# A change to a kernel

A Trainium2 kernel in raw Bass. Each change is traced through the code before it is run; then its result is given, and at the end why.

## The inputs

The reference program's inputs, by name, type and shape:

~~~text
x: float32 [32, 128, 128]
cond_256: float32 [32, 32]
L0_cond_Wq: float32 [128, 128]
L0_cond_Wk: float32 [128, 128]
L0_cond_Wv: float32 [128, 128]
L0_cond_Wo: float32 [128, 128]
L0_cond_g1w: float32 [128, 32]
L0_cond_g1b: float32 [128]
L0_cond_b1w: float32 [128, 32]
L0_cond_b1b: float32 [128]
L0_cond_g2w: float32 [128, 32]
L0_cond_g2b: float32 [128]
L0_cond_b2w: float32 [128, 32]
L0_cond_b2b: float32 [128]
L0_cond_gate_w: float32 [512, 128]
L0_cond_hid_w: float32 [512, 128]
L0_cond_out_w: float32 [128, 512]
~~~

## The kernel

This version passes the check below. Parts that the changes do not touch are left out, as marked.

~~~python
from contextlib import ExitStack
import concourse.bass as bass
from concourse import mybir
ALU = mybir.AluOpType
ACT = mybir.ActivationFunctionType
AX = mybir.AxisListType
F32 = mybir.dt.float32
F32R = mybir.dt.float32r
BF16 = mybir.dt.bfloat16
EPS = 1e-6
def bass_cond_transformer_block(
    nc: bass.Bass,
# ... lines 13 to 20 left out
):
    L, B, D = x.shape
    DT = cond.shape[0]
    H = 16
    DH = D // H
    HC = ffn_out_w.shape[1]
    NB = 4
    G = B // NB
    W = NB * L
    HALVES = 2
    HH = H // HALVES
    HQ = 4
    BEATS = 2 * NB
    BW = HALVES * HQ * L
    WIN = 2
    PB = NB // WIN
    PW = PB * L
    PIECES = WIN * HC
    VW = 32
    VROW = HH * VW + DH
    DEN = HALVES * DH
# ... lines 42 to 48 stand in the diff
    SHIFT = RAW_ROWS
    STK = 16 * 2 * len(Q_PART)
# ... lines 51 to 63 stand in the diff
            return ctx.enter_context(nc.sbuf_tensor(name, shape, dt))
        def bank(name, width=512):
            return ctx.enter_context(nc.psum_tensor(name, [128, width], F32))
        def sem(name):
            return ctx.enter_context(nc.semaphore(name))
# ... lines 69 to 71 left out
        attn_w_s = sb("attn_w_s", [D, 4, D])
        ffn_in_s = sb("ffn_in_s", [D, 2, HC * 128])
        ffn_out_s = sb("ffn_out_s", [128, HC, D])
        qk_hi = sb("qk_hi", [D, 2, D], F32R)
        qk_lo = sb("qk_lo", [D, 2, D], F32R)
        ffn_hi = sb("ffn_hi", [D, 2, HC * 128], F32R)
        ffn_lo = sb("ffn_lo", [D, 2, HC * 128], F32R)
# ... lines 79 to 96 stand in the diff
        ks = [sb(f"ks{u}", [128, HH, W], BF16) for u in range(NBUF)]
        va = [sb(f"va{u}", [L, NB, HALVES * VROW]) for u in range(NBUF)]
        nmax = [sb(f"nmax{u}", [L, 128]) for u in range(2)]
# ... lines 100 to 113 left out
        th = sb("th", [128, 2, PW])
        gated = sb("gated", [128, PW])
        hT = sb("hT", [128, PIECES, PW])
        resid = sb("resid", [L, 2, NB, D])
        score = bank("score", BW)
        raw = bank("raw", BW)
        pv = bank("pv")
        tok = bank("tok")
        ffn = bank("ffn")
        proj = bank("proj")
        s_x = [sem("s_xin0"), sem("s_xin1")]
        s_xrest = sem("s_xrest")
        s_modw, s_modb, s_attnw = sem("s_modw"), sem("s_modb"), sem("s_attnw")
        s_ffnin, s_ffnout = sem("s_ffnin"), sem("s_ffnout")
        s_stack = [sem(f"s_stack{u}") for u in range(NBUF)]
        s_shiftrow = [sem(f"s_shiftrow{u}") for u in range(NBUF)]
# ... lines 130 to 135 stand in the diff
        s_modp, s_mod, s_whi, s_wlo = sem("s_modp"), sem("s_mod"), sem("s_whi"), sem("s_wlo")
        s_sq1 = sem("s_sq1")
        s_ms1, s_inv1, s_xs1, s_xt1, s_xn1, s_hi1, s_lo1 = (sem("s_ms1"), sem("s_inv1"), sem("s_xs1"), sem("s_xt1"),
                                                            sem("s_xn1"), sem("s_hi1"), sem("s_lo1"))
        s_v, s_va = sem("s_v"), sem("s_va")
        s_q, s_qhi, s_qrest, s_qmid, s_qlo = sem("s_q"), sem("s_qhi"), sem("s_qrest"), sem("s_qmid"), sem("s_qlo")
        s_k, s_khi, s_krest, s_kmid, s_klo = sem("s_k"), sem("s_khi"), sem("s_krest"), sem("s_kmid"), sem("s_klo")
        s_raw, s_max, s_maxT, s_shi, s_slo = sem("s_raw"), sem("s_max"), sem("s_maxT"), sem("s_shi"), sem("s_slo")
        s_score, s_exp, s_pv, s_ot, s_tr2, s_rden = (sem("s_score"), sem("s_exp"), sem("s_pv"), sem("s_ot"),
                                                     sem("s_tr2"), sem("s_rden"))
        s_o, s_oTp, s_oT, s_wo, s_x1 = sem("s_o"), sem("s_oTp"), sem("s_oT"), sem("s_wo"), sem("s_x1")
        s_ms2, s_inv2, s_xs2, s_xt2, s_xn2, s_hi2, s_lo2 = (sem("s_ms2"), sem("s_inv2"), sem("s_xs2"), sem("s_xt2"),
                                                            sem("s_xn2"), sem("s_hi2"), sem("s_lo2"))
        s_up, s_tanh, s_gated, s_h, s_y, s_resid, s_fin = (sem("s_up"), sem("s_tanh"), sem("s_gated"), sem("s_h"),
                                                           sem("s_y"), sem("s_resid"), sem("s_fin"))
        def buf(g):
            return g % NBUF
        def stacked(g):
            return STK * (g // NBUF + 1)
        def shifted(g):
            return 32 * (g // NBUF + 1)
        def tile_rows(e, n):
            return slice(HALF_ROWS * e, HALF_ROWS * e + n)
        def batch_cols(t):
# ... lines 160 to 172 stand in the diff
            return bass.ds(g * W + w * PB * D, PB * D)
        block = ctx.enter_context(nc.Block())
        @block.sync
        def _(sp):
            def stack_rows(g, dst, parts, part_of, part, ready):
                sp.wait_ge(ready, g + 1)
# ... lines 179 to 185 stand in the diff
                             shift[:, i, :]).then_inc(s_shiftrow[buf(g)], 16)
            def store(g, w):
                sp.wait_ge(s_fin, WIN * g + w + 1)
                sp.dma_start(out.rearrange("l b d -> l (b d)")[:, window_cols(g, w)],
                             x_s[:, window_cols(g, w)]).then_inc(s_out, 16)
            def stack(g):
                if g >= NBUF:
                    sp.wait_ge(s_score, BEATS * (g - NBUF + 1))
                else:
                    sp.wait_ge(s_zeroq[g], 1)
                    sp.wait_ge(s_zerok[g], 1)
                    sp.wait_ge(s_ones, 1)
                    for i in range(2):
                        sp.dma_start(ks[g][SHIFT + i::HALF_ROWS, :, :].rearrange("p h w -> p (h w)"),
                                     ones[:]).then_inc(s_onerows[g], 16)
                stack_rows(g, ks, kp, K_PART, 0, s_khi)
# ... lines 202 to 208 stand in the diff
            sp.dma_start(mod_b_s[:], mod_b).then_inc(s_modb, 16)
            sp.dma_start(attn_w_s[:], attn_w).then_inc(s_attnw, 16)
            sp.dma_start(x_s[:, W:2 * W], x_cols[:, W:2 * W]).then_inc(s_x[1], 16)
# ... lines 212 to 224 stand in the diff
        def _(pe):
            def split_product(dst, w_hi, w_lo, v_hi, v_lo):
# ... lines 227 to 270 stand in the diff
            def b_maxT(g):
                pe.wait_ge(s_max, BEATS * (g + 1))
                if g == 0:
                    pe.wait_ge(s_nmax0, 2)
                pe.transpose(pv[:, 3 * L:4 * L], nmax[g % 2][:], ident[:]).then_inc(s_maxT, 1)
            def c_score(g, t):
                if t == 0:
                    pe.wait_ge(s_shiftrow[buf(g)], shifted(g))
                    if g < NBUF:
                        pe.wait_ge(s_onerows[g], 32)
                if t % 2 == 0:
                    pe.wait_ge(s_xn1, min(NB * (g + 3) + 2 + t // 2, NB * G))
                if BEATS * g + t > 0:
# ... lines 284 to 291 left out
            def c_pv(g, t, T):
# ... lines 293 to 299 left out
                for e in range(HALVES):
                    for j in range(HQ):
                        at = e * HH * VW + (HQ * (t % 2) + j) * VW
                        mm = pe.matmul(pv[VW * j:VW * j + VW, (t % 2) * L:(t % 2 + 1) * L],
                                       va[buf(g)][:, t // 2, at:at + VW], p_s[:, (BEATS * g + t) % PBUF, pair_cols(e, j)],
                                       start=(e == 0), stop=(e == HALVES - 1))
                mm.then_inc(s_pv, 1)
            def c_tr2(g, i):
# ... lines 308 to 310 left out
                for r in range(2):
                    mm = pe.transpose(tok[:, r * L:(r + 1) * L], ot_s[:, i % 2, r * L:(r + 1) * L], ident[:])
                mm.then_inc(s_tr2, 1)
            def c_tro(g, i):
                pe.wait_ge(s_o, NB * g + i + 1)
                pe.transpose(tok[:, 2 * L:3 * L], o_s[:], ident[:]).then_inc(s_oTp, 1)
            def c_wo(g, i):
                pe.wait_ge(s_oT, NB * g + i + 1)
# ... lines 319 to 324 stand in the diff
            def d_gate_up(g, p):
                w, ch = divmod(p, HC)
                if g == 0 and p == 0:
# ... lines 328 to 345 stand in the diff
                        pe.wait_ge(s_fin, WIN * g + 1)
                pe.wait_ge(s_h, PIECES * g + HC * w + 2 * half + 2)
                for ch in (2 * half, 2 * half + 1):
                    for b in range(PB):
                        mm = pe.matmul(proj[:, b * D:(b + 1) * D], hT[:, HC * w + ch, b * L:(b + 1) * L],
                                       ffn_out_s[:, ch, :], start=(ch == 0 and b == 0), stop=(ch == HC - 1),
                                       skip_group_check=True)
                mm.then_inc(s_y, 1)
            pe.wait_ge(s_modw, 32)
            for i in range(4):
                mm = pe.matmul(tok[:, i * B:(i + 1) * B], mod_w_s[:, i, :], cond_s[:], start=True, stop=True)
# ... lines 357 to 387 stand in the diff
                for g, i in due(T, TR2, NB, 2):
                    c_tr2(g, i)
        @block.scalar
        def _(act):
            def a_mean(g):
                act.wait_ge(s_xrest, 16)
                act.wait_ge(s_inv1, g)
                for b in range(NB):
                    act.activation(sqx[:, b, :], x_s[:, bass.ds(g * W + b * D, D)], ACT.Square, scale=float(D) ** -0.5,
# ... lines 397 to 406 stand in the diff
                act.wait_ge(s_v, g + 1)
                if g < NBUF:
                    act.wait_ge(s_va0[g], 3)
                else:
                    act.wait_ge(s_pv, BEATS * (g - NBUF + 1))
# ... lines 412 to 425 stand in the diff
                if n >= PBUF:
                    act.wait_ge(s_pv, n - PBUF + 1)
                act.activation(p_s[:, n % PBUF, :], score[:], ACT.Exp, scale=SCALE).then_inc(s_exp, 1)
            def c_ot(g, i):
                act.wait_ge(s_pv, BEATS * g + 2 * i + 2)
                if NB * g + i >= 2:
                    act.wait_ge(s_tr2, NB * g + i - 1)
                act.activation(ot_s[:, i % 2, :], pv[:, 0:2 * L], ACT.Copy).then_inc(s_ot, 1)
            def c_oT(g, i):
# ... lines 435 to 437 left out
                act.activation(oT_s[:], tok[:, 2 * L:3 * L], ACT.Copy).then_inc(s_oT, 1)
            def d_norm(g, i):
# ... lines 440 to 442 left out
                act.activation(xn2[:, i, :], pv[:, 2 * L:3 * L], ACT.Identity,
                               scale=mod[:, 2, bass.ds(g * NB + i, 1)],
                               bias=mod[:, 3, bass.ds(g * NB + i, 1)]).then_inc(s_xn2, 1)
            def d_tanh(g, p):
                n = PIECES * g + p
                if n == 0:
                    act.wait_ge(s_table, 1)
# ... lines 450 to 456 stand in the diff
            act.activation(th[:, 0, 0:NB], mhalf[:], ACT.Exp).then_inc(s_table, 1)
            act.wait_ge(s_modp, 1)
            act.wait_ge(s_modb, 16)
            for i in range(4):
# ... lines 461 to 492 stand in the diff
                dve.wait_ge(s_x[g], 16)
                dve.wait_ge(s_inv1, g)
                for b in range(NB):
                    xb = x_s[:, bass.ds(g * W + b * D, D)]
                    dve.scalar_tensor_tensor(out=sqx[:, b, :], in0=xb, scalar=1.0 / D, in1=xb,
                                             op0=ALU.mult, op1=ALU.mult, accum_out=sq1[:, b:b + 1]).then_inc(s_sq1, 1)
            def a_hi(g, n):
                dve.wait_ge(s_xn1, NB * g + 2 * n + 2)
                if n == 0 and g > 0:
# ... lines 502 to 513 stand in the diff
                    if g == 0:
                        dve.wait_ge(s_nmax0, 2)
                    if g >= 2:
# ... lines 517 to 523 stand in the diff
                if g > 0:
                    dve.wait_ge(s_shiftrow[buf(g - 1)], shifted(g - 1))
                dve.tensor_copy(shift[:, 0, :], pv[0:H * NB, 3 * L:4 * L]).then_inc(s_shi, 1)
                dve.wait_ge(s_shi, g + 1)
                dve.tensor_tensor(shift[:, 1, :], pv[0:H * NB, 3 * L:4 * L], shift[:, 0, :],
                                  ALU.subtract).then_inc(s_slo, 1)
            def c_norm(g, i):
                n = NB * g + i
                dve.wait_ge(s_tr2, n + 1)
                heads = tok[:, 0:2 * L].rearrange("l (q v) -> l q v", v=VW)
                dve.reciprocal(rden[:].rearrange("l (q e) -> l q e", e=HALVES),
                               heads[:, :, DEN:DEN + HALVES]).then_inc(s_rden, 1)
# ... lines 536 to 554 left out
            def d_hi(g, i):
                dve.wait_ge(s_xn2, NB * g + i + 1)
                if g > 0:
                    dve.wait_ge(s_up, PIECES * (g - 1) + HC * (i // PB + 1))
                    dve.wait_ge(s_lo2, NB * (g - 1) + i + 1)
                dve.tensor_copy(xn2_hi[:, i, :], xn2[:, i, :]).then_inc(s_hi2, 1)
            def d_hidden(g, p):
                n = PIECES * g + p
                w, ch = divmod(p, HC)
# ... lines 564 to 575 stand in the diff
                dve.wait_ge(s_resid, WIN * g + w + 1)
# ... lines 577 to 625 stand in the diff
        def _(pool):
            def a_inv(g):
                pool.wait_ge(s_sq1, NB * (g + 1))
                pool.tensor_scalar(ms1[:], sq1[:], EPS, None, ALU.add).then_inc(s_ms1, 1)
                pool.wait_ge(s_ms1, g + 1)
                if g > 0:
                    pool.wait_ge(s_xs1, g)
# ... lines 633 to 654 stand in the diff
                if n > 0:
                    pool.wait_ge(s_xs2, n)
                pool.tensor_tensor(inv2[:, i:i + 1], ms2[:, i:i + 1], mhalf[:, 0:1], ALU.pow).then_inc(s_inv2, 1)
            def d_scale(g, i):
# ... lines 659 to 661 left out
                pool.tensor_tensor(xs2[:, i, :], x1[:, i, :], inv2[:, i:i + 1].to_broadcast([L, D]),
                                   ALU.mult).then_inc(s_xs2, 1)
            def d_lo(g, i):
                pool.wait_ge(s_hi2, NB * g + i + 1)
                if g > 0:
                    pool.wait_ge(s_up, PIECES * (g - 1) + HC * (i // PB + 1))
                pool.tensor_tensor(xn2_lo[:, i, :], xn2[:, i, :], xn2_hi[:, i, :].bitcast(F32),
                                   ALU.subtract).then_inc(s_lo2, 1)
            def d_resid(g, w):
                pool.wait_ge(s_x1, NB * g + PB * (w + 1))
                if g > 1:
                    pool.wait_ge(s_fin, WIN * (g - 2) + w + 1)
                pool.tensor_tensor(resid[:, g % 2, PB * w:PB * (w + 1), :], x1[:, PB * w:PB * (w + 1), :],
                                   x_s[:, window_cols(g, w)].rearrange("l (b d) -> l b d", b=PB),
# ... lines 676 to 687 stand in the diff
            zero_keys(0)
            pool.wait_ge(s_mhalf, 1)
            a_inv(0)
# ... lines 691 to 722 stand in the diff
           L0_cond_b1b, L0_cond_g2w, L0_cond_g2b, L0_cond_b2w, L0_cond_b2b, L0_cond_gate_w, L0_cond_hid_w,
           L0_cond_out_w):
# ... lines 725 to 727 left out
    heads, dim = 16, 128
    x, cond = np.asarray(x), np.asarray(cond_256)
    wq, wk, wv, wo = (np.asarray(w) for w in (L0_cond_Wq, L0_cond_Wk, L0_cond_Wv, L0_cond_Wo))
    def half_dim_head(w):
        return w.reshape(2, heads // 2, dim // heads, dim).transpose(0, 2, 1, 3).reshape(dim, dim)
    def pair_rows(w):
        return w.reshape(2, 2, heads // 4, dim // heads, dim).transpose(1, 2, 0, 3, 4).reshape(dim, dim)
# ... lines 735 to 747 left out
    batch, length, _ = x.shape
# ... lines 749 to 752 left out
~~~

## The check

Each version is built for the chip and then run in the instruction-level simulator with its race detector on. The run must end, and the outputs must be finite and agree with the reference within bounds. A version can fail by a data race, a semaphore race, a deadlock, NaN or inf, wrong values, a read of memory that it has not written, or a refusal by the build. The simulator fills memory that was never written with NaN and refuses most reads of bytes that still belong to an earlier tile.

## Change 1, to the kernel above

~~~diff
--- before.py
+++ after.py
@@ -42,7 +42,7 @@
     PARTS = 3
     Q_PART = [0, 0, 0, 1, 1, 2]
     K_PART = [0, 1, 2, 0, 1, 0]
-    NBUF = 4
+    NBUF = 3
     PBUF = 3
     HALF_ROWS = 64
     RAW_ROWS = 62
@@ -51,13 +51,14 @@
     SCALE = float(DH) ** -0.5
     assert D == 128 and L == 128 and W == 512 and B % (2 * NB) == 0 and H * DH == D and HC == 4
     MEAN, XT1, HI1 = -28, -27, -20
-    VALUE, KEY, QUERY = -19, -19, -18
+    VALUE, KEY, QUERY = -11, -19, -18
     STACK = -17
     RAW, MAXT = -11, -3
     PV = 1
     OT, TR2, NORM, TRO, WO, X1, INV2, XT2, HI2, RESID = 2, 2, 2, 3, 3, 4, 5, 6, 7, 6
     FFN, OUT, FINAL = 10, 15, 17
-    FIRST, LAST = MEAN, BEATS * (G - 1) + FINAL + HC
+    LAST = BEATS * (G - 1) + FINAL + HC
+    SPREAD = BEATS * (G - 1) + MAXT + 1 - FFN
     ctx = ExitStack()
     with ctx:
         def sb(name, shape, dt=F32):
@@ -79,18 +80,19 @@
         mod = sb("mod", [D, 4, B])
         ident = sb("ident", [128, 128])
         mhalf = sb("mhalf", [128, NB])
+        zero = sb("zero", [128, 1])
         ones = sb("ones", [H * NB, L], BF16)
         x_s = sb("x_s", [L, B * D])
         sqx = sb("sqx", [L, NB, D])
         sq1 = sb("sq1", [L, NB])
         ms1 = sb("ms1", [L, NB])
         inv1 = sb("inv1", [L, NB])
-        xs1 = sb("xs1", [L, NB, D])
-        xn1 = sb("xn1", [D, 2, NB, L])
+        xs1 = sb("xs1", [L, 2, NB, D])
+        xn1 = sb("xn1", [D, 3, NB, L])
         xn1_hi = sb("xn1_hi", [D, W], F32R)
         xn1_lo = sb("xn1_lo", [D, W], F32R)
-        qp = sb("qp", [D, PARTS, W], BF16)
-        kp = sb("kp", [D, PARTS, W], BF16)
+        qp = sb("qp", [D, 2, PARTS, W], BF16)
+        kp = sb("kp", [D, 2, PARTS, W], BF16)
         q_rest = sb("q_rest", [D, W])
         k_rest = sb("k_rest", [D, W])
         qs = [sb(f"qs{u}", [128, HH, W], BF16) for u in range(NBUF)]
@@ -130,6 +132,7 @@
         s_out = sem("s_out")
         s_ident0, s_ident, s_mhalf, s_nmax0, s_ones, s_table = (sem("s_ident0"), sem("s_ident"), sem("s_mhalf"),
                                                                 sem("s_nmax0"), sem("s_ones"), sem("s_table"))
+        s_zero = sem("s_zero")
         s_va0 = [sem(f"s_va0{u}") for u in range(NBUF)]
         s_onerows = [sem(f"s_onerows{u}") for u in range(NBUF)]
         s_zeroq, s_zerok = [sem(f"s_zeroq{u}") for u in range(NBUF)], [sem(f"s_zerok{u}") for u in range(NBUF)]
@@ -160,13 +163,26 @@
             return slice((t // 2) * L, (t // 2) * L + L)
         def pair_cols(e, j):
             return slice((e * HQ + j) * L, (e * HQ + j + 1) * L)
-        def due(T, first, n=1, every=1):
+        def due(T, first, n=1, every=1, since=0, floor=None):
             out = []
-            for i in range(n):
-                g, off = divmod(T - first - every * i, BEATS)
-                if off == 0 and 0 <= g < G:
-                    out.append((g, i))
+            for g in range(since, G):
+                for i in range(n):
+                    at = BEATS * g + first + every * i
+                    if T == (at if floor is None else max(at, floor)):
+                        out.append((g, i))
             return out
+        def early(g, b):
+            return g == 2 or (g == 3 and b < 2)
+        def xt1_dst(g, b):
+            return tok[:, 0:L] if early(g, b) else score[:, (b % 2) * 512:(b % 2) * 512 + L]
+        def raw_dst(g, t):
+            return score if g == 0 and t % 2 else raw
+        def key_dst(g):
+            return ffn if g == 1 else proj
+        def query_dst(g):
+            return ffn if g == 0 else proj
+        def ffn_dst(n):
+            return ffn[:] if n < SPREAD else (raw[:, 0:512], raw[:, 512:1024], ffn[:])[(n - SPREAD) % 3]
         def scores_in(T):
             return T if 0 <= T < BEATS * G else None
         def window_cols(g, w):
@@ -179,7 +195,7 @@
                 for r in range(len(part_of)):
                     if part_of[r] == part:
                         sp.dma_start(dst[buf(g)][r::DH, :, :].rearrange("p h w -> p (h w)"),
-                                     parts[:, part, :]).then_inc(s_stack[buf(g)], 16)
+                                     parts[:, g % 2, part, :]).then_inc(s_stack[buf(g)], 16)
             def shift_row(g, i, ready):
                 sp.wait_ge(ready, g + 1)
                 sp.dma_start(qs[buf(g)][SHIFT + i::HALF_ROWS, :, :].rearrange("p h w -> p (h w)"),
@@ -202,7 +218,8 @@
                 stack_rows(g, qs, qp, Q_PART, 0, s_qhi)
                 stack_rows(g, ks, kp, K_PART, 1, s_kmid)
                 stack_rows(g, ks, kp, K_PART, 2, s_klo)
-                stack_rows(g, qs, qp, Q_PART, 1, s_qmid)
+                if g > 0:
+                    stack_rows(g, qs, qp, Q_PART, 1, s_qmid)
                 stack_rows(g, qs, qp, Q_PART, 2, s_qlo)
             x_cols = x.rearrange("l b d -> l (b d)")
             sp.dma_start(x_s[:, 0:W], x_cols[:, 0:W]).then_inc(s_x[0], 16)
@@ -212,13 +229,17 @@
             sp.dma_start(ffn_in_s[:], ffn_in_w).then_inc(s_ffnin, 16)
             sp.dma_start(ffn_out_s[:], ffn_out_w).then_inc(s_ffnout, 16)
             sp.dma_start(x_s[:, 2 * W:], x_cols[:, 2 * W:]).then_inc(s_xrest, 16)
-            for T in range(FIRST, LAST + 1):
+            stack(0)
+            stack(1)
+            shift_row(0, 0, s_shi)
+            shift_row(0, 1, s_slo)
+            for T in range(LAST + 1):
                 for g, w in due(T, FINAL, WIN, HC):
                     store(g, w)
-                for g, _ in due(T, MAXT):
+                for g, _ in due(T, MAXT, since=1):
                     shift_row(g, 0, s_shi)
                     shift_row(g, 1, s_slo)
-                for g, _ in due(T, STACK):
+                for g, _ in due(T, STACK, since=2, floor=QUERY + 2 * BEATS + 5):
                     stack(g)
             sp.wait_ge(s_out, 16 * WIN * G)
         @block.tensor
@@ -227,44 +248,59 @@
                 pe.matmul(dst, w_hi, v_hi, start=True, stop=False)
                 pe.matmul(dst, w_hi, v_lo, start=False, stop=False)
                 return pe.matmul(dst, w_lo, v_hi, start=False, stop=True)
-            def a_transpose(g, b, T):
+            def a_transpose(g, b, T=None):
                 pe.wait_ge(s_xs1, g + 1)
-                if scores_in(T) is not None:
-                    pe.wait_ge(s_exp, T + 1)
+                if T is not None:
+                    if scores_in(T) is not None:
+                        pe.wait_ge(s_exp, T + 1)
+                elif early(g, b):
+                    pe.wait_ge(s_xn1, NB * g + b)
                 elif NB * g + b > 1:
                     pe.wait_ge(s_xn1, NB * g + b - 1)
-                at = (b % 2) * 512
-                pe.transpose(score[:, at:at + L], xs1[:, b, :], ident[:]).then_inc(s_xt1, 1)
+                pe.transpose(xt1_dst(g, b), xs1[:, g % 2, b, :], ident[:]).then_inc(s_xt1, 1)
             def a_values(g):
                 pe.wait_ge(s_xn1, NB * (g + 1))
-                if g > NBUF:
-                    pe.wait_ge(s_fin, WIN * (g - NBUF))
-                if g > 0:
-                    pe.wait_ge(s_qrest, g)
+                if g == 0:
+                    pe.wait_ge(s_attnw, 16)
+                    pe.wait_ge(s_krest, 1)
                 else:
-                    pe.wait_ge(s_attnw, 16)
+                    pe.wait_ge(s_qrest, max(g + 1, 3))
+                if g > 3:
+                    pe.wait_ge(s_fin, WIN * (g - 3))
                 for b in range(NB):
-                    mm = pe.matmul(proj[:, b * L:(b + 1) * L], xn1[:, g % 2, b, :], attn_w_s[:, 2, :],
+                    mm = pe.matmul(proj[:, b * L:(b + 1) * L], xn1[:, g % 3, b, :], attn_w_s[:, 2, :],
                                    start=True, stop=True)
                 mm.then_inc(s_v, 1)
             def a_key(g):
-                pe.wait_ge(s_va, g + 1)
                 pe.wait_ge(s_lo1, 2 * (g + 1))
                 if g == 0:
                     pe.wait_ge(s_wlo, 1)
-                split_product(proj[:], qk_hi[:, 1, :], qk_lo[:, 1, :], xn1_hi[:], xn1_lo[:]).then_inc(s_k, 1)
+                elif g == 1:
+                    pe.wait_ge(s_qrest, 1)
+                else:
+                    pe.wait_ge(s_qrest, g)
+                    pe.wait_ge(s_va, g if g > 2 else 1)
+                split_product(key_dst(g)[:], qk_hi[:, 1, :], qk_lo[:, 1, :], xn1_hi[:], xn1_lo[:]).then_inc(s_k, 1)
             def a_query(g):
-                pe.wait_ge(s_krest, g + 1)
-                split_product(proj[:], qk_hi[:, 0, :], qk_lo[:, 0, :], xn1_hi[:], xn1_lo[:]).then_inc(s_q, 1)
+                if g == 1:
+                    pe.wait_ge(s_va, 1)
+                elif g > 1:
+                    pe.wait_ge(s_krest, g + 1)
+                split_product(query_dst(g)[:], qk_hi[:, 0, :], qk_lo[:, 0, :], xn1_hi[:], xn1_lo[:]).then_inc(s_q, 1)
             def b_raw(g, t):
                 if t == 0:
                     pe.wait_ge(s_stack[buf(g)], stacked(g))
-                if BEATS * g + t > 0:
+                if g == 0:
+                    if t == 1:
+                        pe.wait_ge(s_xn1, 2 * NB)
+                    if t >= 2:
+                        pe.wait_ge(s_max, t - 1)
+                else:
                     pe.wait_ge(s_max, BEATS * g + t)
                 for j in range(HQ):
                     for e in range(HALVES):
                         h8 = HQ * (t % 2) + j
-                        mm = pe.matmul(raw[:, pair_cols(e, j)],
+                        mm = pe.matmul(raw_dst(g, t)[:, pair_cols(e, j)],
                                        qs[buf(g)][tile_rows(e, RAW_ROWS), h8, batch_cols(t)],
                                        ks[buf(g)][tile_rows(e, RAW_ROWS), h8, batch_cols(t)], start=True, stop=True)
                 mm.then_inc(s_raw, 1)
@@ -319,6 +355,8 @@
                 pe.matmul(tok[:, 3 * L:4 * L], oT_s[:], attn_w_s[:, 3, :], start=True, stop=True).then_inc(s_wo, 1)
             def d_xt2(g, i, T):
                 pe.wait_ge(s_xs2, NB * g + i + 1)
+                if g == G - 1 and i > 0:
+                    pe.wait_ge(s_xn2, NB * g + i)
                 for f, n in due(T, OT, NB, 2):
                     pe.wait_ge(s_ot, NB * f + n + 1)
                 pe.transpose(pv[:, 2 * L:3 * L], xs2[:, i, :], ident[:]).then_inc(s_xt2, 1)
@@ -328,18 +366,24 @@
                     pe.wait_ge(s_wlo, 2)
                 if ch == 0:
                     pe.wait_ge(s_lo2, NB * g + PB * (w + 1))
-                if PIECES * g + p > 0:
-                    pe.wait_ge(s_h, PIECES * g + p)
+                n = PIECES * g + p
+                if 0 < n < SPREAD:
+                    pe.wait_ge(s_h, n)
+                elif SPREAD <= n < SPREAD + 2:
+                    pe.wait_ge(s_max, BEATS * G)
+                elif n >= SPREAD + 2:
+                    pe.wait_ge(s_h, n - 2)
                 cs = slice(ch * 128, ch * 128 + 128)
                 hi, lo = (x[:, PB * w:PB * (w + 1), :].rearrange("d b l -> d (b l)") for x in (xn2_hi, xn2_lo))
-                split_product(ffn[:, 0:PW], ffn_hi[:, 0, cs], ffn_lo[:, 0, cs], hi, lo)
-                split_product(ffn[:, PW:2 * PW], ffn_hi[:, 1, cs], ffn_lo[:, 1, cs], hi, lo).then_inc(s_up, 1)
+                split_product(ffn_dst(n)[:, 0:PW], ffn_hi[:, 0, cs], ffn_lo[:, 0, cs], hi, lo)
+                split_product(ffn_dst(n)[:, PW:2 * PW], ffn_hi[:, 1, cs], ffn_lo[:, 1, cs], hi, lo).then_inc(s_up, 1)
             def d_out(g, w, half):
                 if g == 0 and w == 0 and half == 0:
                     pe.wait_ge(s_ffnout, 16)
                 if half == 0:
                     if w == 0:
-                        pe.wait_ge(s_qrest, min(g + NBUF + 1, G))
+                        pe.wait_ge(s_qrest, min(g + 5, G))
+                        pe.wait_ge(s_va, min(g + 4, G))
                         if g > 0:
                             pe.wait_ge(s_fin, WIN * g)
                     else:
@@ -357,31 +401,51 @@
             mm.then_inc(s_modp, 1)
             pe.wait_ge(s_mod, 4)
             pe.wait_ge(s_ident, 1)
-            for T in range(FIRST, LAST + 1):
+            for b in range(NB):
+                a_transpose(0, b)
+            a_key(0)
+            a_query(0)
+            for b in range(NB):
+                a_transpose(1, b)
+            a_values(0)
+            a_key(1)
+            a_query(1)
+            for t in range(BEATS):
+                b_raw(0, t)
+                if t >= HQ:
+                    a_transpose(2, t - HQ)
+            b_maxT(0)
+            for t in range(3):
+                b_raw(1, t)
+                if t < 2:
+                    a_transpose(3, t)
+            for T in range(LAST + 1):
                 for g, t in due(T, 0, BEATS):
                     c_score(g, t)
-                for g, t in due(T, RAW, BEATS):
-                    b_raw(g, t)
+                for g, t in due(T, RAW, BEATS, since=1):
+                    if BEATS * g + RAW + t >= 0:
+                        b_raw(g, t)
                 for g, t in due(T, PV, BEATS):
                     c_pv(g, t, T)
                 for g, p in due(T, FFN, PIECES):
                     d_gate_up(g, p)
                 for g, i in due(T, TRO, NB, 2):
                     c_tro(g, i)
-                for g, _ in due(T, VALUE):
+                for g, _ in due(T, VALUE, since=1, floor=QUERY + 2 * BEATS + 5):
                     a_values(g)
-                for g, _ in due(T, MAXT):
+                for g, _ in due(T, MAXT, since=1):
                     b_maxT(g)
-                for g, b in due(T, XT1, NB, 2):
-                    a_transpose(g, b, T)
+                for g, b in due(T, XT1, NB, 2, since=3):
+                    if not early(g, b):
+                        a_transpose(g, b, T)
                 for w in range(WIN):
                     for g, half in due(T, OUT + HC * w, 2):
                         d_out(g, w, half)
                 for g, i in due(T, WO, NB, 2):
                     c_wo(g, i)
-                for g, _ in due(T, KEY):
+                for g, _ in due(T, KEY, since=2, floor=KEY + 2 * BEATS + 4):
                     a_key(g)
-                for g, _ in due(T, QUERY):
+                for g, _ in due(T, QUERY, since=2, floor=QUERY + 2 * BEATS + 4):
                     a_query(g)
                 for g, i in due(T, XT2, NB, 2):
                     d_xt2(g, i, T)
@@ -397,10 +461,10 @@
                                    accum_out=sq1[:, b:b + 1]).then_inc(s_sq1, 1)
             def a_norm(g, b):
                 act.wait_ge(s_xt1, NB * g + b + 1)
-                if b == 0 and g >= 2:
-                    act.wait_ge(s_v, g - 1)
-                    act.wait_ge(s_lo1, 2 * (g - 1))
-                act.activation(xn1[:, g % 2, b, :], score[:, (b % 2) * 512:(b % 2) * 512 + L], ACT.Identity,
+                if b == 0 and g >= 3:
+                    act.wait_ge(s_v, g - 2)
+                    act.wait_ge(s_lo1, 2 * (g - 2))
+                act.activation(xn1[:, g % 3, b, :], xt1_dst(g, b), ACT.Identity,
                                scale=mod[:, 0, bass.ds(g * NB + b, 1)],
                                bias=mod[:, 1, bass.ds(g * NB + b, 1)]).then_inc(s_xn1, 1)
             def a_values(g):
@@ -412,14 +476,14 @@
                 heads = va[buf(g)][:].rearrange("l b (e q) -> l (b e) q", e=HALVES)[:, :, 0:HH * VW]
                 act.activation(heads.rearrange("l n (h v) -> l n h v", v=VW)[:, :, :, 0:DH],
                                proj[:].rearrange("l (n h d) -> l n h d", h=HH, d=DH), ACT.Copy).then_inc(s_va, 1)
-            def a_high(g, ready, dst, done):
+            def a_high(g, ready, src, dst, done):
                 act.wait_ge(ready, g + 1)
-                if g > 0:
-                    act.wait_ge(s_stack[buf(g - 1)], stacked(g - 1))
-                act.activation(dst[:, 0, :], proj[:], ACT.Copy).then_inc(done, 1)
+                if g > 1:
+                    act.wait_ge(s_stack[buf(g - 2)], stacked(g - 2))
+                act.activation(dst[:, g % 2, 0, :], src[:], ACT.Copy).then_inc(done, 1)
             def a_middle(g, ready, rest, dst, done):
                 act.wait_ge(ready, g + 1)
-                act.activation(dst[:, 1, :], rest[:], ACT.Copy).then_inc(done, 1)
+                act.activation(dst[:, g % 2, 1, :], rest[:], ACT.Copy).then_inc(done, 1)
             def c_exp(g, t):
                 n = BEATS * g + t
                 act.wait_ge(s_score, n + 1)
@@ -450,7 +514,16 @@
                 act.wait_ge(s_up, n + 1)
                 if n >= 2:
                     act.wait_ge(s_gated, n - 1)
-                act.activation(th[:, p % 2, :], ffn[:, 0:PW], ACT.Tanh, scale=0.5).then_inc(s_tanh, 1)
+                act.activation(th[:, p % 2, :], ffn_dst(n)[:, 0:PW], ACT.Tanh, scale=0.5).then_inc(s_tanh, 1)
+            def zero_fill(dst, done):
+                act.activation(dst, zero[:].to_broadcast([128, dst.shape[1]]), ACT.Copy).then_inc(done, 1)
+            def stack_middle_queries():
+                act.wait_ge(s_qmid, 1)
+                act.wait_ge(s_zeroq[0], 1)
+                for r in range(len(Q_PART)):
+                    if Q_PART[r] == 1:
+                        act.dma_start(qs[0][r::DH, :, :].rearrange("p h w -> p (h w)"),
+                                      qp[:, 0, 1, :]).then_inc(s_stack[0], 16)
             act.dma_start(mod_w_s[:], mod_w).then_inc(s_modw, 16)
             act.dma_start(cond_s[:], cond).then_inc(s_modw, 16)
             act.wait_ge(s_mhalf, 1)
@@ -461,32 +534,57 @@
                 act.activation(mod[:, i, :], tok[:, i * B:(i + 1) * B], ACT.Identity,
                                bias=mod_b_s[:, i:i + 1]).then_inc(s_mod, 1)
             act.wait_ge(s_mod, 4)
-            for T in range(FIRST, LAST + 1):
+            for b in range(NB):
+                a_norm(0, b)
+            a_high(0, s_k, key_dst(0), kp, s_khi)
+            a_high(0, s_q, query_dst(0), qp, s_qhi)
+            a_middle(0, s_krest, k_rest, kp, s_kmid)
+            a_middle(0, s_qrest, q_rest, qp, s_qmid)
+            stack_middle_queries()
+            for b in range(NB):
+                a_norm(1, b)
+            a_values(0)
+            a_high(1, s_k, key_dst(1), kp, s_khi)
+            a_high(1, s_q, query_dst(1), qp, s_qhi)
+            a_middle(1, s_krest, k_rest, kp, s_kmid)
+            a_middle(1, s_qrest, q_rest, qp, s_qmid)
+            a_mean(2)
+            act.wait_ge(s_zero, 1)
+            zero_fill(qs[2][:].rearrange("d h w -> d (h w)").bitcast(F32), s_zeroq[2])
+            zero_fill(ks[2][:].rearrange("d h w -> d (h w)").bitcast(F32), s_zerok[2])
+            for b in range(NB):
+                a_norm(2, b)
+            a_mean(3)
+            zero_fill(va[1][:].rearrange("l b v -> l (b v)"), s_va0[1])
+            zero_fill(va[2][:].rearrange("l b v -> l (b v)"), s_va0[2])
+            for b in range(2):
+                a_norm(3, b)
+            for T in range(LAST + 1):
                 for g, t in due(T, 0, BEATS):
                     c_exp(g, t)
                 for g, i in due(T, OT, NB, 2):
                     c_ot(g, i)
-                for g, _ in due(T, MEAN):
-                    if g >= 2:
-                        a_mean(g)
+                for g, _ in due(T, MEAN, since=4):
+                    a_mean(g)
                 for g, p in due(T, FFN, PIECES):
                     d_tanh(g, p)
                 for g, i in due(T, TRO, NB, 2):
                     c_oT(g, i)
                 for g, i in due(T, XT2, NB, 2):
                     d_norm(g, i)
-                for g, _ in due(T, VALUE):
+                for g, _ in due(T, VALUE, since=1, floor=QUERY + 2 * BEATS + 5):
                     a_values(g)
-                for g, b in due(T, XT1, NB, 2):
-                    a_norm(g, b)
-                for g, _ in due(T, QUERY):
-                    a_high(g, s_q, qp, s_qhi)
-                for g, _ in due(T, KEY + 1):
+                for g, b in due(T, XT1, NB, 2, since=3):
+                    if not early(g, b):
+                        a_norm(g, b)
+                for g, _ in due(T, QUERY, since=2, floor=QUERY + 2 * BEATS + 4):
+                    a_high(g, s_q, query_dst(g), qp, s_qhi)
+                for g, _ in due(T, KEY + 1, since=2, floor=KEY + 2 * BEATS + 5):
                     a_middle(g, s_krest, k_rest, kp, s_kmid)
-                for g, _ in due(T, QUERY + 1):
+                for g, _ in due(T, QUERY + 1, since=2, floor=QUERY + 2 * BEATS + 5):
                     a_middle(g, s_qrest, q_rest, qp, s_qmid)
-                for g, _ in due(T, KEY):
-                    a_high(g, s_k, kp, s_khi)
+                for g, _ in due(T, KEY, since=2, floor=KEY + 2 * BEATS + 4):
+                    a_high(g, s_k, key_dst(g), kp, s_khi)
         @block.vector
         def _(dve):
             def a_mean(g):
@@ -502,12 +600,15 @@
                     dve.wait_ge(s_q, g)
                     dve.wait_ge(s_lo1, 2 * g)
                 dve.tensor_copy(xn1_hi[:, 2 * n * L:2 * (n + 1) * L],
-                                xn1[:, g % 2, 2 * n:2 * n + 2, :].rearrange("d b l -> d (b l)")).then_inc(s_hi1, 1)
-            def a_rest(g, parts, rest, high, lowest, done):
+                                xn1[:, g % 3, 2 * n:2 * n + 2, :].rearrange("d b l -> d (b l)")).then_inc(s_hi1, 1)
+            def a_rest(g, src, parts, rest, high, lowest, done):
                 dve.wait_ge(high, g + 1)
                 if g > 0:
                     dve.wait_ge(lowest, g)
-                dve.tensor_tensor(rest[:], proj[:], parts[:, 0, :], ALU.subtract).then_inc(done, 1)
+                dve.tensor_tensor(rest[:], src[:], parts[:, g % 2, 0, :], ALU.subtract).then_inc(done, 1)
+            def lowest_queries():
+                dve.wait_ge(s_qmid, 1)
+                dve.tensor_tensor(qp[:, 0, 2, :], q_rest[:], qp[:, 0, 1, :], ALU.subtract).then_inc(s_qlo, 1)
             def b_max(g, t):
                 dve.wait_ge(s_raw, BEATS * g + t + 1)
                 if t == 0:
@@ -517,7 +618,7 @@
                         dve.wait_ge(s_maxT, g - 1)
                 heads = nmax[g % 2][:, 0:H * NB].rearrange("l (e q j b) -> l e q j b", e=HALVES, q=2, j=HQ)
                 dve.tensor_reduce(heads[:, :, t % 2, :, t // 2],
-                                  raw[:].rearrange("l (e j m) -> l e j m", e=HALVES, j=HQ),
+                                  raw_dst(g, t)[:].rearrange("l (e j m) -> l e j m", e=HALVES, j=HQ),
                                   AX.X, ALU.max, negate=True).then_inc(s_max, 1)
             def b_shift(g):
                 dve.wait_ge(s_maxT, g + 1)
@@ -564,12 +665,12 @@
                 dve.wait_ge(s_tanh, n + 1)
                 if n > 0:
                     dve.wait_ge(s_h, n)
-                dve.scalar_tensor_tensor(out=gated[:], in0=th[:, p % 2, :], scalar=1.0, in1=ffn[:, 0:PW],
+                dve.scalar_tensor_tensor(out=gated[:], in0=th[:, p % 2, :], scalar=1.0, in1=ffn_dst(n)[:, 0:PW],
                                          op0=ALU.add, op1=ALU.mult).then_inc(s_gated, 1)
                 dve.wait_ge(s_gated, n + 1)
                 if g > 0:
                     dve.wait_ge(s_y, 2 * WIN * (g - 1) + 2 * w + ch // 2 + 1)
-                dve.scalar_tensor_tensor(out=hT[:, p, :], in0=gated[:], scalar=0.5, in1=ffn[:, PW:2 * PW],
+                dve.scalar_tensor_tensor(out=hT[:, p, :], in0=gated[:], scalar=0.5, in1=ffn_dst(n)[:, PW:2 * PW],
                                          op0=ALU.mult, op1=ALU.mult).then_inc(s_h, 1)
             def d_final(g, w):
                 dve.wait_ge(s_y, 2 * WIN * g + 2 * w + 2)
@@ -577,49 +678,56 @@
                 dve.tensor_tensor(x_s[:, window_cols(g, w)], proj[:, 0:PB * D],
                                   resid[:, g % 2, PB * w:PB * (w + 1), :].rearrange("l b d -> l (b d)"),
                                   ALU.add).then_inc(s_fin, 1)
-            def zero_stack(u):
+            def zero_queries(u):
                 dve.memset(qs[u][:].bitcast(F32), 0.0).then_inc(s_zeroq[u], 1)
-            def surround_values(u):
-                dve.memset(va[u][:], 0.0).then_inc(s_va0[u], 1)
-                dve.wait_ge(s_va0[u], 1)
-                for e in range(HALVES):
-                    heads = va[u][:, :, e * HH * VW:(e + 1) * HH * VW].rearrange("l b (h v) -> l b h v", v=VW)
-                    dve.memset(heads[:, :, :, DEN + e:DEN + e + 1], 1.0).then_inc(s_va0[u], 1)
             dve.memset(ones[:], 1.0).then_inc(s_ones, 1)
-            zero_stack(0)
+            zero_queries(0)
             a_mean(0)
             dve.wait_ge(s_attnw, 16)
             dve.tensor_copy(qk_hi[:], attn_w_s[:, 0:2, :]).then_inc(s_whi, 1)
-            surround_values(0)
             a_mean(1)
-            for T in range(FIRST, LAST + 1):
+            dve.memset(va[0][:], 0.0).then_inc(s_va0[0], 1)
+            a_hi(0, 0)
+            a_hi(0, 1)
+            zero_queries(1)
+            a_rest(0, key_dst(0), kp, k_rest, s_khi, s_klo, s_krest)
+            a_rest(0, query_dst(0), qp, q_rest, s_qhi, s_qlo, s_qrest)
+            lowest_queries()
+            a_hi(1, 0)
+            a_hi(1, 1)
+            a_rest(1, key_dst(1), kp, k_rest, s_khi, s_klo, s_krest)
+            a_rest(1, query_dst(1), qp, q_rest, s_qhi, s_qlo, s_qrest)
+            for t in range(BEATS):
+                b_max(0, t)
+            b_shift(0)
+            a_hi(2, 0)
+            a_hi(2, 1)
+            for t in range(3):
+                b_max(1, t)
+            for T in range(LAST + 1):
                 for g, w in due(T, FINAL, WIN, HC):
                     d_final(g, w)
                 for g, i in due(T, X1, NB, 2):
                     c_x1(g, i)
                 for g, i in due(T, HI2, NB, 2):
                     d_hi(g, i)
-                for g, _ in due(T, KEY + 1):
-                    a_rest(g, kp, k_rest, s_khi, s_klo, s_krest)
-                for g, _ in due(T, QUERY + 1):
-                    a_rest(g, qp, q_rest, s_qhi, s_qlo, s_qrest)
-                    if g == 0:
-                        zero_stack(1)
-                        surround_values(1)
-                        dve.wait_ge(s_ffnin, 16)
-                        dve.tensor_copy(ffn_hi[:], ffn_in_s[:]).then_inc(s_whi, 1)
-                    if g == 1:
-                        surround_values(2)
-                        surround_values(3)
-                for g, t in due(T, RAW, BEATS):
-                    b_max(g, t)
-                for g, _ in due(T, MAXT):
+                for g, _ in due(T, KEY + 1, since=2, floor=KEY + 2 * BEATS + 5):
+                    a_rest(g, key_dst(g), kp, k_rest, s_khi, s_klo, s_krest)
+                for g, _ in due(T, QUERY + 1, since=2, floor=QUERY + 2 * BEATS + 5):
+                    a_rest(g, query_dst(g), qp, q_rest, s_qhi, s_qlo, s_qrest)
+                for g, t in due(T, RAW, BEATS, since=1):
+                    if BEATS * g + RAW + t >= 0:
+                        b_max(g, t)
+                for g, _ in due(T, MAXT, since=1):
                     b_shift(g)
+                if T == HQ:
+                    dve.wait_ge(s_ffnin, 16)
+                    dve.tensor_copy(ffn_hi[:], ffn_in_s[:]).then_inc(s_whi, 1)
                 for g, p in due(T, FFN, PIECES):
                     d_hidden(g, p)
                 for g, i in due(T, NORM, NB, 2):
                     c_norm(g, i)
-                for g, _ in due(T, HI1):
+                for g, _ in due(T, HI1, since=3):
                     a_hi(g, 0)
                     a_hi(g, 1)
         @block.gpsimd
@@ -633,22 +741,23 @@
                 pool.tensor_tensor(inv1[:], ms1[:], mhalf[:], ALU.pow).then_inc(s_inv1, 1)
             def a_scale(g):
                 pool.wait_ge(s_inv1, g + 1)
-                if g > 0:
-                    pool.wait_ge(s_xt1, NB * g)
-                pool.tensor_tensor(xs1[:], x_s[:, bass.ds(g * W, W)].rearrange("l (b d) -> l b d", b=NB),
+                if g > 1:
+                    pool.wait_ge(s_xt1, NB * (g - 1))
+                pool.tensor_tensor(xs1[:, g % 2], x_s[:, bass.ds(g * W, W)].rearrange("l (b d) -> l b d", b=NB),
                                    inv1[:].unsqueeze(2).to_broadcast([L, NB, D]), ALU.mult).then_inc(s_xs1, 1)
             def a_lo(g, n):
                 pool.wait_ge(s_hi1, 2 * g + n + 1)
                 if n == 0 and g > 0:
                     pool.wait_ge(s_q, g)
                 at = slice(2 * n * L, 2 * (n + 1) * L)
-                pool.tensor_tensor(xn1_lo[:, at], xn1[:, g % 2, 2 * n:2 * n + 2, :].rearrange("d b l -> d (b l)"),
+                pool.tensor_tensor(xn1_lo[:, at], xn1[:, g % 3, 2 * n:2 * n + 2, :].rearrange("d b l -> d (b l)"),
                                    xn1_hi[:, at].bitcast(F32), ALU.subtract).then_inc(s_lo1, 1)
             def a_lowest(g, rest, parts, mid, done):
                 pool.wait_ge(mid, g + 1)
-                if g > 0:
-                    pool.wait_ge(s_stack[buf(g - 1)], stacked(g - 1))
-                pool.tensor_tensor(parts[:, 2, :], rest[:], parts[:, 1, :], ALU.subtract).then_inc(done, 1)
+                if g > 1:
+                    pool.wait_ge(s_stack[buf(g - 2)], stacked(g - 2))
+                pool.tensor_tensor(parts[:, g % 2, 2, :], rest[:], parts[:, g % 2, 1, :],
+                                   ALU.subtract).then_inc(done, 1)
             def d_inv(g, i):
                 n = NB * g + i
                 pool.wait_ge(s_ms2, n + 1)
@@ -676,12 +785,16 @@
                                    ALU.add).then_inc(s_resid, 1)
             def zero_keys(u):
                 pool.memset(ks[u][:].bitcast(F32), 0.0).then_inc(s_zerok[u], 1)
-            def zero_queries(u):
-                pool.memset(qs[u][:].bitcast(F32), 0.0).then_inc(s_zeroq[u], 1)
+            def surround_values(u):
+                pool.wait_ge(s_va0[u], 1)
+                for e in range(HALVES):
+                    heads = va[u][:, :, e * HH * VW:(e + 1) * HH * VW].rearrange("l b (h v) -> l b h v", v=VW)
+                    pool.memset(heads[:, :, :, DEN + e:DEN + e + 1], 1.0).then_inc(s_va0[u], 1)
             pool.memset(mhalf[:], -0.5).then_inc(s_mhalf, 1)
             pool.memset(ident[:], 0.0).then_inc(s_ident0, 1)
             pool.memset(nmax[0][:], 0.0).then_inc(s_nmax0, 1)
             pool.memset(nmax[1][:], 0.0).then_inc(s_nmax0, 1)
+            pool.memset(zero[:], 0.0).then_inc(s_zero, 1)
             pool.wait_ge(s_ident0, 1)
             pool.affine_select(out=ident[:], in_=ident[:], compare_op=ALU.not_equal, fill=1.0, base=0,
                                pattern=[[-1, 128]], channel_multiplier=1).then_inc(s_ident, 1)
@@ -691,32 +804,44 @@
             a_scale(0)
             pool.wait_ge(s_whi, 1)
             pool.tensor_tensor(qk_lo[:], attn_w_s[:, 0:2, :], qk_hi[:].bitcast(F32), ALU.subtract).then_inc(s_wlo, 1)
-            for T in range(FIRST, LAST + 1):
+            a_lo(0, 0)
+            a_lo(0, 1)
+            a_inv(1)
+            a_scale(1)
+            zero_keys(1)
+            a_lowest(0, k_rest, kp, s_kmid, s_klo)
+            surround_values(0)
+            a_lo(1, 0)
+            a_lo(1, 1)
+            a_lowest(1, k_rest, kp, s_kmid, s_klo)
+            a_lowest(1, q_rest, qp, s_qmid, s_qlo)
+            a_inv(2)
+            a_scale(2)
+            a_inv(3)
+            a_scale(3)
+            a_lo(2, 0)
+            a_lo(2, 1)
+            surround_values(1)
+            surround_values(2)
+            for T in range(LAST + 1):
                 for g, i in due(T, INV2, NB, 2):
                     d_inv(g, i)
                     d_scale(g, i)
-                for g, _ in due(T, MEAN):
-                    if g > 0:
-                        a_inv(g)
-                        a_scale(g)
-                for g, _ in due(T, KEY + 1):
+                for g, _ in due(T, MEAN, since=4):
+                    a_inv(g)
+                    a_scale(g)
+                for g, _ in due(T, KEY + 1, since=2, floor=KEY + 2 * BEATS + 5):
                     a_lowest(g, k_rest, kp, s_kmid, s_klo)
-                for g, _ in due(T, QUERY + 1):
+                for g, _ in due(T, QUERY + 1, since=2, floor=QUERY + 2 * BEATS + 5):
                     a_lowest(g, q_rest, qp, s_qmid, s_qlo)
-                    if g == 0:
-                        zero_keys(1)
-                        pool.wait_ge(s_whi, 2)
-                        pool.tensor_tensor(ffn_lo[:], ffn_in_s[:], ffn_hi[:].bitcast(F32),
-                                           ALU.subtract).then_inc(s_wlo, 1)
-                        zero_keys(2)
-                        zero_queries(2)
-                        zero_keys(3)
-                        zero_queries(3)
+                if T == HQ + 1:
+                    pool.wait_ge(s_whi, 2)
+                    pool.tensor_tensor(ffn_lo[:], ffn_in_s[:], ffn_hi[:].bitcast(F32), ALU.subtract).then_inc(s_wlo, 1)
                 for g, w in due(T, RESID, WIN, HC):
                     d_resid(g, w)
                 for g, i in due(T, HI2, NB, 2):
                     d_lo(g, i)
-                for g, _ in due(T, HI1):
+                for g, _ in due(T, HI1, since=3):
                     a_lo(g, 0)
                     a_lo(g, 1)
 def kernel(x, cond_256, L0_cond_Wq, L0_cond_Wk, L0_cond_Wv, L0_cond_Wo, L0_cond_g1w, L0_cond_g1b, L0_cond_b1w,
~~~

### Trace

1. Hunks in order.
- Constants: `NBUF` 4→3, `VALUE` -19→-11, new `SPREAD`, `FIRST` dropped.
- Buffers: new `zero`; `xs1` gets 2 slots, `xn1` 3, `qp` and `kp` 2. New semaphore `s_zero`.
- Helpers: `due` gains `since` and `floor`; destinations `xt1_dst`, `raw_dst`, `key_dst`, `query_dst`, `ffn_dst` spread work over score, raw, tok, ffn and proj.
- SP: stacks 0 and 1 go before the loop; the middle queries of group 0 leave SP.
- PE: waits of transpose, values, key, query, raw, gate_up, xt2 and out change; groups 0 to 3 get a prologue.
- ACT: prologue, zero fills, two DMAs into `qs[0]`.
- DVE: prologue, `lowest_queries`, `ffn_hi` at T=4.
- Pool: prologue, `surround_values`, `ffn_lo` at T=5.

2. Space. One buffer set fewer frees 8192+8192+8448 = 24832 bytes per partition. Growth is 2048 (`xs1`) + 2048 (`xn1`) + 6144 (`qp`, `kp`) plus the small `zero`. The total falls.

3. Who initialises the three sets? `qs` comes from DVE (0, 1) and ACT (2). `ks` comes from Pool (0, 1) and ACT (2). `va` comes from DVE (0) and ACT (1, 2), then Pool writes ones after `pool.wait_ge(s_va0[u], 1)`. Each `s_va0[u]` ends at 1+2 = 3, as `act.wait_ge(s_va0[g], 3)` needs. `zero` is set before `act.wait_ge(s_zero, 1)`. The fills are F32 SBUF copies of 2048 and 2112 elements, legal on ScalarE.

4. Does `s_stack[0]` still count right? Group 0 has ten SP DMAs and two ACT DMAs: 12·16 = 192 = STK. Only the full total is awaited. ACT's DMAs wait for `s_zeroq[0]` and `s_qmid`. Could group 3's increments meet a late wait for 192? `stack(3)` needs `s_khi >= 4`, hence key 3, hence Pool's `a_lo(3)` at T=4, which Pool issues after the `a_lowest(2)` calls at T=2 and 3. The waits come first.

5. `s_qlo` now has two incrementers. DVE's `lowest_queries` makes 1; Pool's group 1 makes 2. Pool needs `s_qmid >= 2`, which needs `a_rest(1, query...)`, and that itself waits `s_qlo >= 1`. The increments are ordered.

6. The proj and ffn banks in the prologue. Key 0→proj, query 0→ffn. Values 0→proj waits `s_krest >= 1`, which implies ACT's read. Key 1→ffn waits `s_qrest >= 1`; query 1→proj waits `s_va >= 1`. Key 2 (T=1) waits `s_qrest >= 2`; query 2 (T=2) waits `s_krest >= 3`; values 1 (T=3) waits `s_qrest >= 3`.

7. Values 2 falls at T=5 and waits only `s_xn1 >= 12` and `s_qrest >= 3`. Is ACT's read of values 1 finished? At T=4 `c_score(0,4)` waits `s_xn1 >= min(4*3+2+2, ...)` = 16. The sixteenth increment is `a_norm(3,3)`, issued by ACT at T=3 after `a_values(1)`. The Trainium skill's PSUM page describes the ScalarE queue as strict FIFO, so PE's pass through 16 puts the old read behind it. No overlap on proj.

8. Steady proj use. Key 3 (T=5) waits `s_va >= 3`. Values 3 at T=13 waits `s_qrest >= 4`; key 4 waits `s_va >= 4`; query 4 is at T=14. `d_out(0,0)` at T=15 waits `s_qrest >= 5` and `s_va >= 4`. Its last half for window 1 is T=20. Values 4 at T=21 waits `s_fin >= 2`, which DVE gives first thing in T=21. Query 5 (T=22) comes before `d_out(1,0)` at T=23, which waits `s_qrest >= 6` and `s_va >= 5`. At the end both minima become G.

9. Score and tok. Raw(0,1) enters score after `s_xn1 >= 8`; raw(0,3) after `s_max >= 2`, so same-parity destinations are always drained. Raw(1,0) waits `s_max >= 8`, hence `c_score(0,0)` follows the last max on score. Early transposes into tok wait `s_xn1 >= 4g+b`, one at a time, and start after `s_mod >= 4`. `c_score(0,0)` waits 14, the count after norm (3,1), so tok is drained before the loop uses it. Norm (3,2) is due at T=1, giving 15 at T=2; (4,0) at T=5 gives 17 at T=6. These agree.

10. `xn1` and `xs1` slots. Norm (g,0) overwrites slot g-3 after `s_v >= g-2` and `s_lo1 >= 2(g-2)`: for g=3, 1 and 2; for g=4, 2 and 4. Values 1 at T=3 precedes norm (4,0) at T=5. `a_scale(g)` waits `s_xt1 >= 4(g-1)`, all transposes of g-2. For `kp`/`qp`, high 2 waits for stack 0's 192; high 5 waits `s_stack[0] >= 384`. Pool's lowest has the same wait.

11. Prologue deadlock. PE's transposes for 1 need ACT norms, after ACT's middle parts of group 0; these need DVE `a_rest(0)`, after only memsets, and key/query 0, already issued. ACT's `a_values(0)` needs Pool `surround_values(0)`, which follows `a_lowest(0)`, fed by `s_kmid`. Transpose 2 needs Pool `a_scale(2)`, fed by ACT `a_mean(2)`, issued before the norms of 2. Transpose 3 needs `a_mean(3)`, issued after norm 2, whose transposes PE issued earlier. DVE's `a_hi(2)` needs 12 norms, then `b_max(1,0)` frees raw(1,1). No cycle.

12. Loop handoff. Raw(1,3) has T = 8-11+3 = 0, following the prologue's t=0..2 on both PE and DVE. Stack 2 is at T=3; its middle and lowest queries are also T=3; raw(2,0) needs it at T=5. Stack 3 at T=7 waits `s_score >= 8`, reached at T=7; raw(3,0) comes at T=13. `s_pv >= 8` for values 3 is reached at T=8.

13. The tail of gate_up. Piece n runs at T=n+10, so n=SPREAD is T=8G-10, after the last raw (8G-12) and maxT (8G-11); it waits `s_max >= 8G`. SPREAD+2 returns to ffn with `s_h >= SPREAD`; SPREAD+3 reuses raw's first bank with `s_h >= SPREAD+1`. Three slots and a lag of two fit exactly. Before this, ffn at n=0 follows key 1's readers through `s_qrest >= 2`. `ffn_lo` at T=5 precedes T=10.

14. Some waits of `c_score`, `c_pv` and `c_tr2` are left out. The c_pv read of `va` is nevertheless behind ACT's copies wherever it depends on an exponential of its group, since values g is issued at least several beats earlier on ACT.

15. Forecast: no fault is found in the printed lines. The riskiest access is values 2 overwriting proj at T=5, closed by `c_score(0,4)`'s `s_xn1` wait plus FIFO order on ACT. The remaining risk is that a left-out wait assumed the old prologue.

Verdict before the run: it passes the check (chance of passing: 84 in 100).

### Result

The version passed the check. It also gave the right result on a Trainium2 chip.

## Why change 1 passed

A near version failed with a data race:

~~~text
PsumBankConflict: PSUM bank conflict (core 0): PE WRITE(pv) and the earlier Activation READ(pv) both use PSUM bank 4, partitions 0-31, and nothing orders them: the earlier instruction is Activation instruction #325 and engine PE is only synchronized with Activation instructions through #323.
Prior Instruction I-4230 : ACT Activation wait:S[s_lo2]>=27 out=[dt.float32@xn2_set+256:[[512, 128], [1, 128]]] in=[dt.float32@pv_set+256:[[512, 128], [1, 128]], dt.float32@mod_set+126:[[128, 128], [1, 1]], dt.float32@mod_set+94:[[128, 128], [1, 1]], 0] func=ActivationFunctionType.Identity  update:S[s_xn2]++1
[cut]
~~~

From that version to this one:

~~~diff
--- before.py
+++ after.py
@@ -164,9 +164,10 @@
         def pair_cols(e, j):
             return slice((e * HQ + j) * L, (e * HQ + j + 1) * L)
-        def due(T, first, n=1, every=1, since=0, floor=0):
+        def due(T, first, n=1, every=1, since=0, floor=None):
             out = []
             for g in range(since, G):
                 for i in range(n):
-                    if T == max(BEATS * g + first + every * i, floor):
+                    at = BEATS * g + first + every * i
+                    if T == (at if floor is None else max(at, floor)):
                         out.append((g, i))
             return out
@@ -355,4 +356,6 @@
             def d_xt2(g, i, T):
                 pe.wait_ge(s_xs2, NB * g + i + 1)
+                if g == G - 1 and i > 0:
+                    pe.wait_ge(s_xn2, NB * g + i)
                 for f, n in due(T, OT, NB, 2):
                     pe.wait_ge(s_ot, NB * f + n + 1)
~~~

It holds most narrowly in `pv` after the last score. The trace left that bank out.

The message's `xn2_set+256`, `pv_set+256` and `s_lo2>=27` name the normalisation of group 7, i=2, with G=8. ACT issues it at T=66. The PE write is, likely, `d_xt2(7,3)` at T=68. It writes the same `pv[:, 2 * L:3 * L]`, so data as well as bank is at stake.

Earlier groups are likely covered by later score and PV work, whose waits are partly left out. For i=1, `s_ot` at T=64 covers norm 0; for i=2, `s_oT` at T=65 covers norm 1. For i=3 the old `s_h >= 58` would imply tanh 57 at T=67, behind the norm in ACT's FIFO. With SPREAD=44, `pe.wait_ge(s_h, n - 2)` asks 56, implying only tanh 55 at T=65. `d_out` at T=68 also asks 56.

The added `pe.wait_ge(s_xn2, NB * g + i)` asks 31, which is that very norm. The `floor=None` edit moves nothing in the printed schedule.

The rule, from the message and the Trainium skill's PSUM page: two engines' accesses to one bank and quadrant must be ordered. The near version was not run on the chip.

The trace in hindsight. The forecast was right, but the trace missed the decisive place. Step 1 lists xt2 among the changed waits and no later step examines it. Step 13 checked the lag of two for ffn and raw, not the PE-to-ACT ordering that the tighter wait had also given `pv`. Step 11 is false at "after only memsets": before `a_rest(0, ...)` DVE also issues two `a_mean`, the `qk_hi` copy with `dve.wait_ge(s_attnw, 16)`, and two `a_hi(0, ...)`, which need group 0's norms. No cycle follows. Step 14 rests on left-out `c_pv` lines. The pass settles the doubt in step 15 about left-out waits for this build and shape.

To carry over. When a PSUM ring loosens a wait from n to n-2, list every other bank whose cross-engine order that wait carried, and recheck the last group, where score and PV work no longer supplies it.
